# A change to a kernel

A Trainium2 kernel in Tile for eight cores. Each change is traced through the code before it is run; then its result is given, and at the end why.

## The inputs

From the reference program:

~~~python
kernel_name = 'mk_hybrid_d1_jaxref_r4_1cff83'
~~~

The reference program's inputs, by name, type and shape, before any split over the cores:

~~~text
L0_attn_a_x: bfloat16 [8, 1024, 256]
L0_attn_a_Wq: bfloat16 [256, 256]
L0_attn_a_Wk: bfloat16 [256, 256]
L0_attn_a_Wv: bfloat16 [256, 256]
L0_attn_a_Wo: bfloat16 [256, 256]
L0_attn_b_Wq: bfloat16 [256, 256]
L0_attn_b_bq: bfloat16 [256]
L0_attn_b_Wk: bfloat16 [256, 256]
L0_attn_b_bk: bfloat16 [256]
L0_attn_b_Wv: bfloat16 [256, 256]
L0_attn_b_bv: bfloat16 [256]
L0_attn_b_Wo: bfloat16 [256, 256]
L0_attn_b_bo: bfloat16 [256]
L0_ffn_wf: bfloat16 [256, 256]
L0_ffn_uf: bfloat16 [256, 256]
L0_ffn_bf: bfloat16 [256]
L0_ffn_wi: bfloat16 [256, 256]
L0_ffn_ui: bfloat16 [256, 256]
L0_ffn_bi: bfloat16 [256]
L0_ffn_wc: bfloat16 [256, 256]
L0_ffn_uc: bfloat16 [256, 256]
L0_ffn_bc: bfloat16 [256]
L0_ffn_wo: bfloat16 [256, 256]
L0_ffn_uo: bfloat16 [256, 256]
L0_ffn_bo: bfloat16 [256]
L0_ffn_in_c: bfloat16 [256]
~~~

## The kernel

This version passes the check below.

~~~python
from contextlib import ExitStack
import ml_dtypes
import numpy as np
from concourse import bass, mybir
from concourse.two_stream_order import TwoStreamOrderEnforcer
BF = mybir.dt.bfloat16
F32 = mybir.dt.float32
ACT = mybir.ActivationFunctionType
ALU = mybir.AluOpType
P = 128
NT = 8
JT = 4
H = 16
PTB = 10
LEAD = 4
UNITS = [(0, 2), (2, 2), (4, 2), (6, 1), (7, 1)]
NU = len(UNITS)
def input_shard_spec():
    return {"L0_attn_a_x": (("core_a", "core_b", "hbm"), None, None)}
def bf(a):
    return np.asarray(a, np.float32).astype(ml_dtypes.bfloat16)
def tables():
    p = np.arange(P)
    parts = {}
    parts["tri"] = (np.arange(P)[None, :] >= p[:, None]).astype(np.float32)
    parts["blk"] = (p[:, None] // 16 == np.arange(136)[None, :] // 17).astype(np.float32)
    slopes = (np.float32(2.0 ** (-8.0 / H)) ** np.arange(1, H + 1, dtype=np.float32)).astype(np.float32)
    hi = bf(slopes).astype(np.float32)
    mid = bf(slopes - hi).astype(np.float32)
    t = np.arange(1024)
    part = [(t // 256) * 256, t % 256]
    posq = np.zeros((P, 1024), np.float32)
    posk = np.zeros((P, 1024), np.float32)
    cq = np.zeros((P, 4), np.float32)
    ck = np.zeros((P, 4), np.float32)
    for h in range(H):
        r, tt = 32 * (h % 4) + 16, h // 4
        cq[r:r + 4, tt] = ck[r + 4:r + 8, tt] = [hi[h], hi[h], mid[h], mid[h]]
        ck[r + 8, tt] = 1.0
        for i in range(4):
            posk[r + i] = part[i % 2]
            posq[r + 4 + i] = -part[i % 2]
    parts["posq"] = posq
    parts["posk"] = posk
    parts["neg"] = np.where(np.arange(P)[None, :] >= p[:, None], 0.0, -30000.0)
    col = {}
    n = 0
    for k, v in parts.items():
        col[k] = (n, n + v.shape[1])
        n += v.shape[1]
    tb = bf(np.concatenate(list(parts.values()), 1))
    f = np.zeros((P, 24), np.float32)
    f[:, 16:20] = cq
    f[:, 20:24] = ck
    for h in range(8):
        f[:, h] = p // 16 == h
    for g in range(4):
        f[:, 8 + g] = p // 32 == g
    f[:, 13] = -0.5
    return tb, col, f
def chunks(n):
    return [(a, min(n, a + 2)) for a in range(0, n, 2)]
def kernel(tc, ins, outs):
    nc = tc.nc
    out = outs[0]
    I = {k[3:]: v for k, v in ins.items()}
    with ExitStack() as es:
        cst = es.enter_context(tc.sbuf_pool(name="cst", bufs=1))
        w1 = es.enter_context(tc.sbuf_pool(name="w1", bufs=1))
        qk = es.enter_context(tc.sbuf_pool(name="qk", bufs=2))
        wk = es.enter_context(tc.sbuf_pool(name="wk", bufs=2))
        w3 = es.enter_context(tc.sbuf_pool(name="w3", bufs=4))
        pacc = es.enter_context(tc.psum_pool(name="pacc", bufs=1))
        pff = es.enter_context(tc.psum_pool(name="pff", bufs=2))
        ppj = es.enter_context(tc.psum_pool(name="ppj", bufs=1))
        psb = es.enter_context(tc.psum_pool(name="psb", bufs=4))
        X = cst.tile([P, NT, 256], BF, name="X")
        xin = I["attn_a_x"][0].rearrange("(j p) d -> p j d", p=P)
        tb_np, tcol, tf_np = tables()
        TB = cst.tile([P, tb_np.shape[1]], BF, name="TB")
        TF = cst.tile([P, 24], F32, name="TF")
        IDT = cst.tile([P, P], BF, name="IDT")
        tb_d = nc.inline_tensor(tb_np, name="tb_table")
        tf_d = nc.inline_tensor(tf_np, name="tf_table")
        id_d = nc.inline_tensor(bf(np.eye(P)), name="id_table")
        W = {}
        warm = cst.tile([P, 1], F32, name="warm")
        nc.vector.memset(warm[:], 0.0)
        nc.scalar.activation(warm[:], warm[:], ACT.Softplus)
        FN = ("wc", "wf", "wi", "wo", "uc", "uf", "ui", "uo")
        QX0 = qk.tile([P, 2, 8, 512], BF, name="qk")
        FW = qk.tile([P, 8, 2, 256], BF, name="qk")
        def load_w(eng, n):
            if n[:4] == "ffn_":
                W[n] = FW[:, FN.index(n[4:])]
            else:
                W[n] = cst.tile([P, 2, 256], BF, name="W_" + n)[:]
            eng.dma_start(out=W[n], in_=I[n].rearrange("(e p) d -> p e d", p=P))
        nc.sync.dma_start(out=X[:, 0:2, :], in_=xin[:, 0:2, :])
        nc.scalar.dma_start(out=TF[:], in_=tf_d[:])
        nc.sync.dma_start(out=X[:, 2:4, :], in_=xin[:, 2:4, :])
        nc.scalar.dma_start(out=IDT[:], in_=id_d[:])
        load_w(nc.scalar, "attn_a_Wq")
        load_w(nc.sync, "attn_a_Wk")
        load_w(nc.sync, "attn_a_Wv")
        load_w(nc.sync, "attn_a_Wo")
        nc.sync.dma_start(out=TB[:], in_=tb_d[:])
        for n in FN:
            load_w(nc.sync, "ffn_" + n)
        nc.sync.dma_start(out=X[:, 4:8, :], in_=xin[:, 4:8, :])
        BG = cst.tile([P, 4, 2], BF, name="BG")
        W255 = cst.tile([P, 4, 2], BF, name="W255")
        ROWS = cst.tile([P, 2, 256], BF, name="ROWS")
        for k, n in enumerate(("bc", "bf", "bi", "bo")):
            nc.sync.dma_start(out=BG[:, k, :], in_=I["ffn_" + n].rearrange("(c p) -> p c", p=P))
        C0 = cst.tile([P, 2], BF, name="C0")
        nc.sync.dma_start(out=C0[:], in_=I["ffn_in_c"].rearrange("(c p) -> p c", p=P))
        row = {}
        def load_row(n):
            row[n] = ROWS[:, len(row), :]
            nc.sync.dma_start(out=row[n][0:1, :], in_=I[n].rearrange("(o d) -> o d", o=1))
        ones = cst.tile([P, P], BF, name="ones")
        VB = cst.tile([P, NT, H, 17], BF, name="VB")
        ones1 = cst.tile([P, 1], BF, name="ones1")
        WKP = cst.tile([P, 2, H, 32], BF, name="WKP")
        WQP = cst.tile([P, 2, H, 32], BF, name="WQP")
        BQK = cst.tile([P, 8], BF, name="BQK")
        SQK = cst.tile([P, 8], F32, name="SQK")
        def late_memsets():
            nc.gpsimd.memset(ROWS[:], 0.0)
            nc.gpsimd.memset(ones[:], 0.0)
            nc.gpsimd.memset(ones[0:1, :], 1.0)
            nc.gpsimd.memset(BQK[:], 0.0)
            nc.gpsimd.memset(ones1[:], 1.0)
            nc.gpsimd.memset(WQP[:], 0.0)
            nc.gpsimd.memset(WKP[:], 0.0)
            nc.gpsimd.memset(VB[:, :, :, 16:17], 1.0)
        def late_loads():
            for n in ("Wq", "Wk", "Wv", "Wo"):
                load_w(nc.sync, "attn_b_" + n)
            for n in ("bv", "bo"):
                load_row("attn_b_" + n)
            for k, n in enumerate(("bq", "bk")):
                for h in range(4):
                    nc.sync.dma_start(out=BQK[32 * h:32 * h + 16, 4 * k:4 * k + 4], in_=I["attn_b_" + n].rearrange("(t h d) -> h d t", h=4, d=16)[h])
        def T(n, rows=P):
            a, b = tcol[n]
            return TB[0:rows, a:b]
        ident = IDT[:]
        RXT = [cst.tile([P, JT, 256], BF, name=f"RXT{p}") for p in range(4)]
        HR = [cst.tile([P, JT, 256], BF, name=f"HR{p}") for p in range(2)]
        GR = [cst.tile([P, 8, n, 256], BF, name=f"GR{t}") for t, n in UNITS]
        SCR = [g[:].rearrange("p b j d -> p (b j d)")[:, 1024 * k:1024 * k + 1024] for g in GR[0:2] for k in range(4)]
        mm = nc.tensor.matmul
        WT = {}
        def trans_w(names, dst, scales, eng, pool, tag):
            ps = pool.tile([P, 2, 2, 256], BF, name=tag)
            for k, n in enumerate(names):
                for dc in range(2):
                    for eh in range(2):
                        nc.tensor.transpose(ps[:, k, dc, eh * P:(eh + 1) * P], W[n][:, eh, dc * P:(dc + 1) * P], ident)
            for k in range(len(names)):
                if eng == "act":
                    nc.scalar.activation(dst(k), ps[:, k], ACT.Copy, scale=scales[k])
                else:
                    nc.vector.tensor_scalar(dst(k), ps[:, k], scales[k], None, ALU.mult)
        AT_W = cst.tile([P, 4, 2, 256], BF, name="AT_W")
        last_pow = [None]
        last_ln = [None]
        def behind(ins):
            return tc.issue_after(ins.ins) if ins is not None else ExitStack()
        last_mm = [None]
        def layernorm(src, dst, tag, after=True):
            n = src.shape[1]
            st = w3.tile([P, n, 6], F32, name=tag + "st")
            mv = w3.tile([P, n, 2], F32, name=tag + "mv")
            rs = w3.tile([P, n], F32, name=tag + "rs")
            for j in range(n):
                nc.vector.bn_stats(st[:, j, :], src[:, j, :])
                nc.vector.bn_aggr(mv[:, j, :], st[:, j, :])
            ve = w3.tile([P, n], F32, name=tag + "ve")
            nc.vector.tensor_scalar(ve[:], mv[:, :, 1], 1e-5, None, ALU.add)
            with behind(cc.triggers[-1] if cc.triggers and after else None):
                last_pow[0] = nc.gpsimd.tensor_tensor(rs[:], ve[:], TF[:, 13:14].to_broadcast([P, n]), ALU.pow)
            for j in range(n):
                last_ln[0] = nc.vector.tensor_scalar(dst[:, j, :], src[:, j, 0:dst.shape[2]], mv[:, j, 0:1], rs[:, j:j + 1], ALU.subtract, ALU.mult)
        def copy(eng, o, i):
            if eng == "act":
                nc.scalar.activation(o, i, ACT.Copy)
            else:
                nc.vector.tensor_copy(o, i)
        def transpose_piece(src, eng, name, pool, tag):
            n = src.shape[1]
            ps = pool.tile([P, 2, n, P], BF, name=tag)
            o = (w1 if name == "oT" else wk).tile([P, 2, n, P], BF, name=name)
            for a, b in chunks(n):
                for j in range(a, b):
                    for dc in range(2):
                        nc.tensor.transpose(ps[:, dc, j, :], src[:, j, dc * P:(dc + 1) * P], ident)
                copy(eng, o[:, :, a:b, :], ps[:, :, a:b, :])
            return o
        def ln_T(src, eng, tag, pool, ptag, after=True):
            n = src.shape[1]
            xh = w1.tile([P, n, 256], BF, name=tag + "xh")
            w = 256
            if tag == "f":
                w = 255
                nc.vector.memset(xh[:, :, 255:256], 1.0)
            for a, b in chunks(n):
                layernorm(src[:, a:b, :], xh[:, a:b, 0:w], tag, after)
            return transpose_piece(xh, eng, tag + "xT", pool, ptag)
        X1 = cst.tile([P, NT, 256], BF, name="X1")
        VA = cst.tile([P, NT, H, 17], BF, name="VA")
        SM = [cst.tile([P, 2, 136], BF, name=f"SM{c}") for c in range(NT)]
        SA = [None, None]
        last_sp = []
        def a_prep(p):
            xT = ln_T(X[:, 4 * p:4 * p + 4, :], "dve", "a", *((psb, "sb") if p else (ppj, "pj")), False)
            if p == 0:
                trans_w(["attn_a_Wq", "attn_a_Wk"], lambda k: AT_W[:, k], [1.0, 1.0], "act", psb, "sb")
            qf, kf = (SCR[3 * p + k].rearrange("p (u c) -> p u c", u=2) for k in range(2))
            sp = [SCR[6 + k].rearrange("p (u c) -> p u c", u=2) for k in range(2)]
            QX = QX0 if p == 0 else qk.tile([P, 2, 8, 512], BF, name="qk")
            kt = SCR[3 * p + 2].rearrange("p (j d) -> p j d", j=JT)
            def proj(w, tokens, consume):
                def fill(o, u):
                    if tokens:
                        for jj in range(2):
                            for dc in range(2):
                                last_mm[0] = mm(o[:, jj * 256:(jj + 1) * 256], xT[:, dc, 2 * u + jj, :], AT_W[:, w, dc], start=dc == 0, stop=dc == 1)
                    else:
                        for dc in range(2):
                            last_mm[0] = mm(o, AT_W[:, w, dc, u * P:(u + 1) * P], xT[:, dc], start=dc == 0, stop=dc == 1)
                for u in range(2):
                    ps = psb.tile([P, 1, 512], F32, name="sb")
                    fill(ps[:, 0], u)
                    consume(slice(u, u + 1), ps[:])
            sps = {}
            for w in (0, 1):
                sps[w] = sp[w]
                proj(w, False, lambda sl, ps: nc.scalar.activation(sps[w][:, sl], ps, ACT.Softplus))
                if w == 0:
                    nc.vector.tensor_scalar(qf, sps[0], 1e-6, None, ALU.add)
                    for h in range(4):
                        nc.vector.tensor_scalar(QX[:, :, h, :], sps[0], 1e-6, TF[:, h:h + 1], ALU.add, ALU.mult)
                else:
                    nc.vector.tensor_scalar(kf, sps[1], 1e-6, None, ALU.add)
            if p == 0:
                with tc.issue_after(last_mm[0].ins):
                    trans_w(["attn_a_Wv", "attn_a_Wo"], lambda k: AT_W[:, 2 + k], [1.0, 1.0], "act", psb, "sb")
            kts = sp[1]
            proj(1, True, lambda sl, ps: last_sp.append(nc.scalar.activation(kts[:, sl], ps, ACT.Softplus)))
            nc.vector.tensor_scalar(kt.rearrange("p (u a) d -> p u (a d)", u=2), kts, 1e-6, None, ALU.add)
            va = VA[:, 4 * p:4 * p + 4, :, 0:16].rearrange("p (u a) h d -> p u (a h) d", u=2)
            proj(2, True, lambda sl, ps: nc.scalar.activation(va[:, sl], ps.rearrange("p u (a d) -> p u a d", d=16), ACT.Copy))
            for h in range(4, 8):
                nc.vector.tensor_scalar(QX[:, :, h, :], sps[0], 1e-6, TF[:, h:h + 1], ALU.add, ALU.mult)
            ot = wk.tile([P, JT, 256], BF, name="ot")
            SA[p] = (qf, kf, QX, kt, ot)
        def a_state(p):
            qf, kf, QX, kt, ot = SA[p]
            for j in range(JT):
                c = 4 * p + j
                if c == NT - 1:
                    break
                st = ppj.tile([P, 2, 136], F32, name="pj")
                for g in range(2):
                    mm(st[:, g, :], kt[:, j, g * P:(g + 1) * P], VA[:, c, 8 * g:8 * g + 8, :], start=True, stop=c == 0)
                    if c > 0:
                        mm(st[:, g, :], ident, SM[c - 1][:, g, :], start=False, stop=True)
                nc.vector.tensor_tensor(SM[c][:], st[:], T("blk").unsqueeze(1).broadcast_to([P, 2, 136]), ALU.mult)
        def a_loop(p, j):
            qf, kf, QX, kt, ot = SA[p]
            c = 4 * p + j
            AM = wk.tile([P, 2, 8, P], BF, name="AM")
            for k in range(4):
                g, hs = k // 2, slice(4 * (k % 2), 4 * (k % 2) + 4)
                ps = psb.tile([P, 4, P], F32, name="sb")
                last_mm[0] = mm(ps[:], kf[:, g, j * P:(j + 1) * P], QX[:, g, hs, j * P:(j + 1) * P])
                if k % 2 == 0:
                    nc.vector.tensor_tensor(AM[:, g, hs], ps[:], T("tri").unsqueeze(1).broadcast_to([P, 4, P]), ALU.mult)
                else:
                    nc.scalar.activation(AM[:, g, hs], ps[:], ACT.Copy)
                    nc.gpsimd.affine_select(AM[:, g, hs], AM[:, g, hs], pattern=[[0, 4], [1, P]], compare_op=ALU.is_ge, fill=0.0, base=0, channel_multiplier=-1)
            acc = pacc.tile([P, H, 17], F32, name="acc")
            first = True
            if c > 0:
                for g in range(2):
                    mm(acc[:, 8 * g:8 * g + 8, :], qf[:, g, j * P:(j + 1) * P], SM[c - 1][:, g, :], start=first, stop=False, skip_group_check=True)
                    first = False
            for h in range(H):
                mm(acc[:, h, :], AM[:, h // 8, h % 8, :], VA[:, c, h, :], start=first, stop=h == H - 1, skip_group_check=True)
                first = False
            accs = w3.tile([P, H, 17], F32, name="accs")
            nc.scalar.activation(accs[:], acc[:], ACT.Copy)
            den = w3.tile([P, H, 1], F32, name="den")
            nc.vector.tensor_scalar(den[:], accs[:, :, 16:17], 1e-6, None, ALU.add)
            rec = w3.tile([P, H, 1], F32, name="rec")
            nc.vector.reciprocal(rec[:], den[:])
            nc.gpsimd.tensor_tensor(ot[:, j, :].rearrange("p (h d) -> p h d", h=H), accs[:, :, 0:16], rec[:].broadcast_to([P, H, 16]), ALU.mult)
        def a_out(p, q):
            ot = SA[p][4]
            oT = transpose_piece(ot[:, 2 * q:2 * q + 2, :], "act", "oT", ppj, "pj")
            ps = ppj.tile([P, 2, 256], F32, name="pj")
            for jj in range(2):
                for dc in range(2):
                    mm(ps[:, jj], oT[:, dc, jj, :], AT_W[:, 3, dc], start=dc == 0, stop=dc == 1)
            a = 4 * p + 2 * q
            nc.vector.tensor_tensor(X1[:, a:a + 2, :], ps[:], X[:, a:a + 2, :], ALU.add)
            exchange(RXT[p][:, 2 * q:2 * q + 2, :], X1[:, a:a + 2, :], sems[2 * p + q])
        WG = cst.tile([P, 2, 768], BF, name="WG")
        UG = cst.tile([P, 2, 768], BF, name="UG")
        WOT = cst.tile([P, 2, 256], BF, name="WOT")
        UOT = cst.tile([P, 2, 256], BF, name="UOT")
        C2 = cst.tile([P, 2, 64], BF, name="C2")
        def ffn_fold():
            nc.gpsimd.tensor_copy(W255[:], FW[:, 0:4, :, 255])
            nc.gpsimd.tensor_tensor(FW[:, 0:4], FW[:, 0:4], W255[:].unsqueeze(3).broadcast_to([P, 4, 2, 256]), ALU.subtract)
            nc.gpsimd.tensor_copy(FW[:, 0:4, :, 255], BG[:])
        def ffn_weights():
            views = [("ffn_wc", WG[:, :, 0:256], 1.0), ("ffn_wf", WG[:, :, 256:512], 0.5),
                     ("ffn_wi", WG[:, :, 512:768], 0.5), ("ffn_uc", UG[:, :, 0:256], 0.5),
                     ("ffn_uf", UG[:, :, 256:512], 0.25), ("ffn_ui", UG[:, :, 512:768], 0.25),
                     ("ffn_wo", WOT[:], 1.0), ("ffn_uo", UOT[:], 0.5)]
            for a in range(0, 8, 2):
                vs = views[a:a + 2]
                trans_w([v[0] for v in vs], lambda k: vs[k][1], [v[2] for v in vs], "act", pff, "ff")
            nc.vector.tensor_scalar(C2[:], C0[:].unsqueeze(2).broadcast_to([P, 2, 64]), 2.0, None, ALU.mult)
        def attn_b_weights():
            nc.gpsimd.tensor_scalar(WQP[:, :, :, 0:16], W["attn_b_Wq"].rearrange("p c (h d) -> p c h d", h=H), 0.25, None, ALU.mult)
            nc.gpsimd.tensor_copy(WKP[:, :, :, 0:16], W["attn_b_Wk"].rearrange("p c (h d) -> p c h d", h=H))
            nc.gpsimd.tensor_scalar(SQK[:, 0:4], BQK[:, 0:4], 0.25, None, ALU.mult)
            nc.gpsimd.tensor_copy(SQK[:, 4:8], BQK[:, 4:8])
            nc.gpsimd.tensor_tensor(SQK[:], SQK[:], TF[:, 16:24], ALU.add)
        def ffn_in(src, last):
            return ln_T(src, "dve", "f", *((ppj, "pj") if last else (pff, "ff")))
        def ffn(src, last, after=None, RX=None):
            n = src.shape[1]
            m = 16 * n
            n = src.shape[1]
            RX = RX or ffn_in(src, last)
            G = w3.tile([P, 8, m], BF, name="G")
            nc.vector.tensor_copy(G[:, 0:2], C2[:, :, 0:m])
            for b in range(8):
                if last:
                    ps = psb.tile([P, 6, m], F32, name="sb")[:]
                else:
                    ps = pff.tile([P, 6, m], F32, name="ff")[:]
                for ch in range(6):
                    for dc in range(2):
                        mm(ps[:, ch, :].rearrange("p (j i) -> p j i", j=n), WG[:, dc, ch * P:(ch + 1) * P], RX[:, dc, :, 16 * b:16 * b + 16], start=ch == 0 and dc == 0, stop=False, skip_group_check=True)
                for dc in range(2):
                    for ch in range(6):
                        mm(ps[:, ch, :], UG[:, dc, ch * P:(ch + 1) * P], G[:, dc, :], start=False, stop=ch == 5 and dc == 1, skip_group_check=True)
                with behind(after if b == 0 else None):
                    nc.scalar.activation(G[:, 2:8], ps, ACT.Tanh)
                AB = w3.tile([P, 4, m], BF, name="AB")
                nc.vector.scalar_tensor_tensor(AB[:], G[:, 4:8], 1.0, G[:, 0:4], ALU.add, ALU.mult)
                G = w3.tile([P, 8, m], BF, name="G")
                nc.vector.scalar_tensor_tensor(G[:, 0:2], AB[:, 0:2], 0.5, AB[:, 2:4], ALU.mult, ALU.add)
            def tail(done, after=None):
                CB = w1.tile([P, 2, n, 8, 16], BF, name="CB")
                with behind(after):
                    nc.vector.tensor_copy(CB[:].rearrange("p c j b i -> p (c j) b i"), G[:, 0:2].rearrange("p c (j i) -> p (c j) i", j=n).unsqueeze(2).broadcast_to([P, 2 * n, 8, 16]))
                h = w1.tile([P, n, 256], BF, name="fh")
                for a, b in chunks(n):
                    ps = psb.tile([P, b - a, 256], F32, name="sb") if last else pff.tile([P, b - a, 256], F32, name="ff")
                    for j in range(a, b):
                        for dc in range(2):
                            mm(ps[:, j - a], RX[:, dc, j, :], WOT[:, dc], start=j == a and dc == 0, stop=False, skip_group_check=True)
                    for j in range(a, b):
                        for dc in range(2):
                            mm(ps[:, j - a], CB[:, dc, j].rearrange("p b i -> p (b i)"), UOT[:, dc], start=False, stop=j == b - 1 and dc == 1, skip_group_check=True)
                    nc.scalar.activation(h[:, a:b, :], ps[:], ACT.Tanh)
                    done(a, h[:, a:b, :])
            return tail
        X2 = cst.tile([P, NT, 256], BF, name="X2")
        X3 = X
        KP = [None, None]
        SB = [None, None]
        def b_prep(p):
            xT = ln_T(X2[:, 4 * p:4 * p + 4, :], "dve", "a", *((pff, "ff") if p else (ppj, "pj")))
            pos = [TB[:, tcol[n][0] + 512 * p:tcol[n][0] + 512 * p + 512] for n in ("posq", "posk")]
            KP[p] = qk.tile([P, 4, 4, 512], BF, name="qk")
            QT = wk.tile([P, 4, 512], BF, name="QT")
            KT = w1.tile([P, 4, 512], BF, name="KT")
            ob = wk.tile([P, JT, 256], BF, name="ot")
            SB[p] = (QT, ob)
            def unit():
                if p == 0:
                    return tuple(psb.tile([P, 512], F32, name="sb")[:] for _ in range(2))
                return tuple(pff.tile([P, 512], F32, name="ff")[:] for _ in range(2))
            def qkunit(o, wp, k, tt, dst):
                for dc in range(2):
                    mm(o, wp[:, dc, 4 * tt:4 * tt + 4, :].rearrange("p h d -> p (h d)"), xT[:, dc], start=dc == 0, stop=dc == 1)
                nc.vector.scalar_tensor_tensor(dst, o, SQK[:, 4 * k + tt:4 * k + tt + 1], pos[k], ALU.add, ALU.add)
            def part(tt):
                k, q = unit()
                qkunit(k, WKP, 1, tt, KT[:, tt])
                qkunit(q, WQP, 0, tt, QT[:, tt])
                for g in range(4):
                    if g == 3:
                        nc.scalar.activation(KP[p][:, tt, g, :], KT[:, tt], ACT.Copy, scale=TF[:, 8 + g:9 + g])
                    else:
                        nc.vector.tensor_scalar(KP[p][:, tt, g, :], KT[:, tt], TF[:, 8 + g:9 + g], None, ALU.mult)
            def vpart():
                for u, o in enumerate(unit()):
                    mm(o.rearrange("p (a d) -> p a d", a=2), ones[:], row["attn_b_bv"].unsqueeze(1).broadcast_to([P, 2, 256]), start=True, stop=False, skip_group_check=True)
                    for jj in range(2):
                        for dc in range(2):
                            mm(o[:, jj * 256:(jj + 1) * 256], xT[:, dc, 2 * u + jj, :], W["attn_b_Wv"][:, dc], start=False, stop=jj == 1 and dc == 1, skip_group_check=True)
                    a = 4 * p + 2 * u
                    copy("act" if u else "dve", VB[:, a:a + 2, :, 0:16], o.rearrange("p (a h d) -> p a h d", a=2, h=H))
            return [vpart] + [lambda tt=tt: part(tt) for tt in range(4)]
        order = TwoStreamOrderEnforcer(tc, min_lead=LEAD)
        RALL = cst.tile([P, NT, H, 1], F32, name="RALL")
        GOOD = cst.tile([P, 16], BF, name="GOOD")
        GALL = cst.tile([P, 8, 16], BF, name="GALL")
        FLAG = cst.tile([1, 1], mybir.dt.int32, name="FLAG")
        def b_check():
            lim = w3.tile([P, 2], F32, name="lim", bufs=1)
            r = RALL[:].rearrange("p j h o -> p (j h o)")
            nc.vector.tensor_reduce(lim[:, 0:1], r, mybir.AxisListType.X, ALU.max)
            nc.vector.tensor_reduce(lim[:, 1:2], r, mybir.AxisListType.X, ALU.min)
            nc.vector.tensor_scalar(lim[:, 0:1], lim[:, 0:1], 1e30, None, ALU.is_le)
            nc.vector.tensor_scalar(GOOD[:], lim[:, 1:2].broadcast_to([P, 16]), 1e-30, lim[:, 0:1], ALU.is_ge, ALU.mult)
        def b_flag():
            ps = ppj.tile([1, 8], F32, name="pj")
            mm(ps[:], ones1[:], GALL[:, :, 0], start=True, stop=True)
            n = w3.tile([1, 1], F32, name="ngood", bufs=1)
            nc.vector.tensor_reduce(n[:], ps[:], mybir.AxisListType.X, ALU.add)
            nc.vector.tensor_copy(FLAG[:], n[:])
        def b_rowmax(p):
            QT, ob = SB[p]
            for hg in range(4):
                for j in range(JT):
                    Z = w3.tile([P, P], BF, name="Z", bufs=2)
                    nc.vector.memset(Z[:], 0.0)
                    for h in range(4):
                        mx = w3.tile([P, 2], F32, name="mx", bufs=2)
                        for kp in range(p + 1):
                            n = 512 if kp < p else P * (j + 1)
                            ps = psb.tile([P, 512], F32, name="sb")
                            mm(ps[:, 0:n], QT[:, hg, j * P:(j + 1) * P], KP[kp][:, hg, h, 0:n], start=True, stop=kp < p)
                            if kp == p:
                                mm(ps[:, n - P:n], T("neg"), ident, start=False, stop=True)
                            nc.vector.tensor_reduce(mx[:, kp:kp + 1], ps[:, 0:n], mybir.AxisListType.X, ALU.max)
                        if p:
                            nc.vector.tensor_tensor(mx[:, 0:1], mx[:, 0:1], mx[:, 1:2], ALU.max)
                        nc.vector.tensor_scalar(Z[:, 32 * h + 24:32 * h + 25], mx[:, 0:1], -1.0, None, ALU.mult)
                    ps = psb.tile([P, P], BF, name="sb")
                    nc.tensor.transpose(ps[:], Z[:], ident)
                    nc.vector.tensor_tensor(QT[:, hg, j * P:(j + 1) * P], QT[:, hg, j * P:(j + 1) * P], ps[:], ALU.add)
        def b_loop(t0, n, hgs=range(4), ordered=True, after={}):
            p, j0 = divmod(t0, 4)
            QT, ob = SB[p]
            for hg in hgs:
                acc = pacc.tile([P, n, 4, 17], F32, name="acc")
                first = True
                if n == 2:
                    items = [(kt, h, 2, 0) for kt in range(t0 + 1) for h in (0, 2)] + [(t0 + 1, 0, 4, P)]
                else:
                    items = [(kt, 0, 4, 0) for kt in range(t0 + 1)]
                for kt, h0, nh, qs in items:
                    nq = P * n - qs
                    ps = psb.tile([P, nh, nq], F32, name="sb")
                    PT = w3.tile([P, nh, nq], BF, name="PT", bufs=PTB)
                    lead, trail = [], []
                    pem = 2 - h0 if kt >= t0 and hg == 0 else 0
                    for h in range(nh):
                        lead.append(mm(ps[:, h], KP[kt // 4][:, hg, h0 + h, (kt % 4) * P:(kt % 4 + 1) * P], QT[:, hg, P * j0 + qs:P * (j0 + n)], start=True, stop=h >= pem))
                        if h < pem:
                            lead.append(mm(ps[:, h, 0:P], ident, T("neg"), start=False, stop=True))
                    if ordered:
                        order.add_leading(lead)
                    nc.scalar.activation(PT[:], ps[:], ACT.Exp)
                    if kt >= t0 and pem < nh:
                        m = pem
                        with behind(after.get(hg, {}).get("pool")):
                            nc.gpsimd.affine_select(PT[:, m:, 0:P], PT[:, m:, 0:P], pattern=[[0, nh - m], [1, P]], compare_op=ALU.is_ge, fill=0.0, base=0, channel_multiplier=-1)
                    for h in range(nh):
                        for c in range(nq // P):
                            trail.append(mm(acc[:, c + qs // P, h0 + h, :], PT[:, h, c * P:(c + 1) * P], VB[:, kt, 4 * hg + h0 + h, :], start=first, stop=False, skip_group_check=True))
                            first = False
                    if ordered:
                        order.add_trailing(trail)
                rec = RALL[:, t0:t0 + n, 4 * hg:4 * hg + 4, :]
                with tc.high_priority():
                    with behind(after.get(hg, {}).get("dve")):
                        nc.vector.reciprocal(rec, acc[:, :, :, 16:17])
                    nc.vector.tensor_tensor(ob[:, j0:j0 + n, 64 * hg:64 * hg + 64].rearrange("p j (h d) -> p j h d", h=4), acc[:, :, :, 0:16], rec.broadcast_to([P, n, 4, 16]), ALU.mult)
        def b_out(t0, n):
            p, j0 = divmod(t0, 4)
            QT, ob = SB[p]
            ps = ppj.tile([P, 2, n, P], BF, name="pj")
            oT = wk.tile([P, 2, n, P], BF, name="oTb")
            for dc in range(2):
                for j in range(n):
                    nc.tensor.transpose(ps[:, dc, j, :], ob[:, j0 + j, dc * P:(dc + 1) * P], ident)
            last = nc.vector.tensor_copy(oT[:], ps[:])
            ps = ppj.tile([P, n, 256], F32, name="pj")
            mm(ps[:], ones[:], row["attn_b_bo"].unsqueeze(1).broadcast_to([P, n, 256]), start=True, stop=False, skip_group_check=True)
            for j in range(n):
                for dc in range(2):
                    mm(ps[:, j], oT[:, dc, j, :], W["attn_b_Wo"][:, dc], start=False, stop=j == n - 1 and dc == 1, skip_group_check=True)
            nc.vector.tensor_tensor(X3[:, t0:t0 + n, :], ps[:], X2[:, t0:t0 + n, :], ALU.add)
            exchange(RXT[2 + p][:, j0:j0 + n, :], X3[:, t0:t0 + n, :], sems[8 + UNITS.index((t0, n))])
            return last
        cc, sems = None, None
        stores = []
        PAT = "R (S i) f -> S (R i) f"
        def exchange(dst, src, sem):
            inc = cc.remote_dma_broadcast_einops(dst.rearrange("p j d -> p (j d)"), src.rearrange("p j d -> p (j d)"), remote_sem=sem, rearrange=PAT, sizes={"i": 16})
            cc.wait_inc(sem, inc, acquire=[dst])
        def ret(p):
            def done(a, h):
                q = a // 2
                exchange(HR[p][:, a:a + 2, :], h, sems[4 + 2 * p + q])
                t = 4 * p + a
                nc.vector.tensor_tensor(X2[:, t:t + 2, :], X1[:, t:t + 2, :], HR[p][:, a:a + 2, :], ALU.add)
            return done
        def final(base):
            def done(a, h):
                t = base + a
                n = h.shape[1]
                k = UNITS.index((t, n))
                ob = wk.tile([P, n, 256], BF, name="fo")
                nc.vector.tensor_tensor(ob[:], h, RXT[2 + t // 4][:, t % 4:t % 4 + n], ALU.add)
                g = GR[k]
                sem = sems[8 + NU + k]
                o = ob[:].rearrange("p j d -> p (j d)")
                inc = cc.remote_dma_broadcast_einops(g[:].rearrange("p b j d -> p b (j d)"), o, remote_sem=sem, repeat="R (b i) f -> S (R i) b f", sizes={"i": 16})
                cc.wait_inc(sem, inc, acquire=[g[:]])
                for j in range(n):
                    dst = out[:, P * (t + j):P * (t + j + 1), :].rearrange("b t d -> t b d")
                    stores.append(nc.sync.dma_start(out=dst, in_=g[:, :, j, :]))
            return done
        with tc.collective(replica_groups=[list(range(8))],
                           shared_outs=[t[:] for t in RXT + HR + GR + [GALL]], sems=9 + 2 * NU) as cc:
            sems = list(cc.sems)
            a_prep(0)
            with tc.issue_after(last_pow[0].ins):
                nc.gpsimd.memset(VA[:, :, :, 16:17], 1.0)
                late_memsets()
            a_state(0)
            for j in range(JT):
                a_loop(0, j)
                if j == 2:
                    loop_mm = last_mm[0]
                if j % 2:
                    a_out(0, j // 2)
            late_loads()
            ffn_fold()
            with tc.issue_after(loop_mm.ins):
                ffn_weights()
            RX = ffn_in(RXT[0][:], False)
            a_prep(1)
            tail = ffn(RXT[0][:], False, last_sp[-1], RX)
            a_state(1)
            for j in range(JT):
                a_loop(1, j)
                if j == 1:
                    a_out(1, 0)
            a_out(1, 1)
            tail(ret(0))
            attn_b_weights()
            tail = ffn(RXT[1][:], False)
            parts = b_prep(0)
            parts[0]()
            parts[1]()
            b_loop(0, 2, [0])
            for hg in range(1, 4):
                parts[hg + 1]()
                b_loop(0, 2, [hg])
            tail(ret(1))
            for part in b_prep(1):
                part()
            b_out(0, 2)
            b_loop(2, 2)
            b_out(2, 2)
            tail = ffn(RXT[2][:], False)
            b_loop(4, 2)
            b_out(4, 2)
            fin = final(0)
            def fin0(a, h):
                if a:
                    b_loop(6, 1)
                    b_out(6, 1)
                    tails.append(ffn(RXT[3][:, 0:3, :], False))
                    pows.append((last_ln[0], last_pow[0]))
                fin(a, h)
            tails, pows = [], []
            tail(fin0)
            b_loop(7, 1, after={1: {"dve": pows[0][0], "pool": pows[0][1]}})
            with tc.issue_after(b_out(7, 1).ins):
                b_check()
            inc = cc.remote_dma_broadcast_einops(GALL[:], GOOD[:], remote_sem=sems[8 + 2 * NU], repeat="R p f -> S p R f")
            cc.wait_inc(sems[8 + 2 * NU], inc, acquire=[GALL[:]])
            tails.append(ffn(RXT[3][:, 3:4, :], True))
            tails[0](final(4), last_ln[0])
            tails[1](final(7))
            b_flag()
        with tc.issue_after(stores[NT - 2].ins):
            flag = nc.values_load(FLAG[0:1, 0:1], engines=mybir.ALL_ENGINES, min_val=0, max_val=1024)
        with tc.If(flag < 1024, name="guard"):
            with tc.collective(replica_groups=[list(range(8))],
                               shared_outs=[t[:] for t in RXT[2:] + GR], sems=2 * NU) as cc:
                sems = [None] * 8 + list(cc.sems)
                for p in range(2):
                    b_rowmax(p)
                for u in UNITS:
                    b_loop(*u, ordered=False)
                    b_out(*u)
                ffn(RXT[2][:], False)(final(0))
                ffn(RXT[3][:, 0:3, :], False)(final(4))
                ffn(RXT[3][:, 3:4, :], False)(final(7))
~~~

## The check

Each version is built for the chip and then run in the instruction-level simulator with its race detector on. The run must end, and the outputs must be finite and agree with the reference within bounds. A version can fail by a data race, a semaphore race, a deadlock, NaN or inf, wrong values, a read of memory that it has not written, or a refusal by the build. The simulator fills memory that was never written with NaN and refuses most reads of bytes that still belong to an earlier tile. Tile gives a tile its slot at its first write; tiles of one tag take their slots in the order in which the code first writes them, while other ready work may be reordered; a deadlock over slots is found when the kernel is built.

## Change 1, to the kernel above

~~~diff
--- before.py
+++ after.py
@@ -339,29 +339,42 @@
             m = 16 * n
             n = src.shape[1]
             RX = RX or ffn_in(src, last)
-            G = w3.tile([P, 8, m], BF, name="G")
-            nc.vector.tensor_copy(G[:, 0:2], C2[:, :, 0:m])
+            def gates():
+                if last:
+                    t = [w3.tile([P, 4, 1, m], BF, name=f"Gh{d}") for d in range(2)]
+                    return t, lambda d: t[d][:, 0, 0]
+                t = [w3.tile([P, 4, 2, m], BF, name="G")]
+                return t, lambda d: t[0][:, 0, d]
+            S, c2 = gates()
+            nd = 2 // len(S)
+            for d, g in enumerate(S):
+                nc.vector.tensor_copy(g[:, 0], C2[:, nd * d:nd * d + nd, 0:m])
             for b in range(8):
                 if last:
-                    ps = psb.tile([P, 6, m], F32, name="sb")[:]
+                    ps = [psb.tile([P, 3, 1, m], F32, name="sb") for d in range(2)]
                 else:
-                    ps = pff.tile([P, 6, m], F32, name="ff")[:]
-                for ch in range(6):
+                    ps = [pff.tile([P, 3, 2, m], F32, name="ff")]
+                for d, o in enumerate(ps):
                     for dc in range(2):
-                        mm(ps[:, ch, :].rearrange("p (j i) -> p j i", j=n), WG[:, dc, ch * P:(ch + 1) * P], RX[:, dc, :, 16 * b:16 * b + 16], start=ch == 0 and dc == 0, stop=False, skip_group_check=True)
+                        for k in range(3):
+                            for e in range(nd):
+                                ch = 2 * k + nd * d + e
+                                mm(o[:, k, e].rearrange("p (j i) -> p j i", j=n), WG[:, dc, ch * P:(ch + 1) * P], RX[:, dc, :, 16 * b:16 * b + 16], start=dc == 0 and k == 0 and e == 0, stop=False, skip_group_check=True)
                 for dc in range(2):
-                    for ch in range(6):
-                        mm(ps[:, ch, :], UG[:, dc, ch * P:(ch + 1) * P], G[:, dc, :], start=False, stop=ch == 5 and dc == 1, skip_group_check=True)
-                with behind(after if b == 0 else None):
-                    nc.scalar.activation(G[:, 2:8], ps, ACT.Tanh)
-                AB = w3.tile([P, 4, m], BF, name="AB")
-                nc.vector.scalar_tensor_tensor(AB[:], G[:, 4:8], 1.0, G[:, 0:4], ALU.add, ALU.mult)
-                G = w3.tile([P, 8, m], BF, name="G")
-                nc.vector.scalar_tensor_tensor(G[:, 0:2], AB[:, 0:2], 0.5, AB[:, 2:4], ALU.mult, ALU.add)
-            def tail(done, after=None):
-                CB = w1.tile([P, 2, n, 8, 16], BF, name="CB")
-                with behind(after):
-                    nc.vector.tensor_copy(CB[:].rearrange("p c j b i -> p (c j) b i"), G[:, 0:2].rearrange("p c (j i) -> p (c j) i", j=n).unsqueeze(2).broadcast_to([P, 2 * n, 8, 16]))
+                    for d, o in enumerate(ps):
+                        for k in range(3):
+                            for e in range(nd):
+                                ch = 2 * k + nd * d + e
+                                mm(o[:, k, e], UG[:, dc, ch * P:(ch + 1) * P], c2(dc), start=False, stop=dc == 1 and k == 2 and e == nd - 1, skip_group_check=True)
+                N, cn = gates()
+                for g, o, q in zip(S, ps, N):
+                    with behind(after if b == 0 else None):
+                        nc.scalar.activation(g[:, 1:4], o[:], ACT.Tanh)
+                    AB = w3.tile([P, 2, nd, m], BF, name="AB" + "h" * last, bufs=4)
+                    nc.vector.scalar_tensor_tensor(AB[:], g[:, 2:4], 1.0, g[:, 0:2], ALU.add, ALU.mult)
+                    nc.vector.scalar_tensor_tensor(q[:, 0], AB[:, 0], 0.5, AB[:, 1], ALU.mult, ALU.add)
+                S, c2 = N, cn
+            def tail(done):
                 h = w1.tile([P, n, 256], BF, name="fh")
                 for a, b in chunks(n):
                     ps = psb.tile([P, b - a, 256], F32, name="sb") if last else pff.tile([P, b - a, 256], F32, name="ff")
@@ -370,7 +383,7 @@
                             mm(ps[:, j - a], RX[:, dc, j, :], WOT[:, dc], start=j == a and dc == 0, stop=False, skip_group_check=True)
                     for j in range(a, b):
                         for dc in range(2):
-                            mm(ps[:, j - a], CB[:, dc, j].rearrange("p b i -> p (b i)"), UOT[:, dc], start=False, stop=j == b - 1 and dc == 1, skip_group_check=True)
+                            mm(ps[:, j - a], c2(dc)[:, 16 * j:16 * j + 16].unsqueeze(1).broadcast_to([P, 8, 16]), UOT[:, dc], start=False, stop=j == b - 1 and dc == 1, skip_group_check=True)
                     nc.scalar.activation(h[:, a:b, :], ps[:], ACT.Tanh)
                     done(a, h[:, a:b, :])
             return tail
@@ -597,7 +610,7 @@
             inc = cc.remote_dma_broadcast_einops(GALL[:], GOOD[:], remote_sem=sems[8 + 2 * NU], repeat="R p f -> S p R f")
             cc.wait_inc(sems[8 + 2 * NU], inc, acquire=[GALL[:]])
             tails.append(ffn(RXT[3][:, 3:4, :], True))
-            tails[0](final(4), last_ln[0])
+            tails[0](final(4))
             tails[1](final(7))
             b_flag()
         with tc.issue_after(stores[NT - 2].ins):
~~~

### Trace

1. Hunks, in order.
   - In `ffn`, the `G` tile [P,8,m] becomes `gates()`: one [P,4,2,m] tile `G` when not `last`, or two [P,4,1,m] tiles `Gh0`/`Gh1` when `last`.
   - PSUM: one `ff` tile [P,3,2,m] in `pff`, or two `sb` tiles [P,3,1,m] in `psb` per step. Matmul order becomes dc outer, then gate k, then half e.
   - With `last`, the activation and the two `scalar_tensor_tensor` run per half. Tag `AB` becomes [P,2,nd,m], with `ABh` for `last`.
   - `tail` loses `CB` (w1) and its `after`. UOT's stationary operand becomes a zero-step view of the cell state.
   - The call `tails[0](final(4), last_ln[0])` loses its second argument.

2. Shapes at the start.
   - Not last, m=64: `S` has one tile and `nd = 2 // len(S)` = 2. `g[:, 0]` is [P,2,64] and `C2[:, 0:2, 0:64]` is [P,2,64].
   - With three blocks, m=48.
   - Last, m=16: two tiles, nd=1; `g[:, 0]` is [P,1,16] and `C2[:, d:d+1, 0:16]` matches.
   - The accessor `c2(d)` gives `t[0][:, 0, d]` [P,64] or `t[d][:, 0, 0]` [P,16]. Each lambda closes over the `t` of its own `gates()` call, so late binding does not mix steps.

3. Does the channel map still pick the right gate? WG columns are wc 0:256, wf 256:512, wi 512:768, so ch 0-1 is wc, 2-3 wf, 4-5 wi. `ch = 2 * k + nd * d + e`:
   - Not last, d=0: (k,e)=(0,0)→0, (0,1)→1, (1,0)→2, up to (2,1)→5.
   - Last: d=0 gives 0, 2, 4 and d=1 gives 1, 3, 5.

   All six channels appear once per dc, and each half holds its own c, f and i columns.

4. Gate arithmetic. Before: `G[:,0:2]` state, 2:4 candidate, 4:6 f, 6:8 i. Now index 0 is state, and `g[:, 1:4]` takes tanh of k=0,1,2, which is candidate, f, i. `AB = (g[:,2:4]+1)*g[:,0:2]` gives (f+1)·c in `AB[:,0]` and (i+1)·candidate in `AB[:,1]`. Then `q[:, 0] = 0.5*AB[:,0] + AB[:,1]`. The formula and dtypes match the removed lines, elementwise per half. Splitting halves is legal because the coupling between halves is only in the matmuls, which read both `c2(0)` and `c2(1)`.

5. PSUM bits. An `ff` tile is 3*2*64*4 = 1536 bytes, one bank. Start is set at dc=0, k=0, e=0, the first matmul written to that tile. The Trainium skill's PSUM page says such a matmul clears the bits of the whole bank over the written quadrants, and later ones overwrite where the bit is clear and add where it is set. So dc=0 for the other five channels overwrites, dc=1 adds, and the UG matmuls add. No second start occurs in the tile.
   - Last: two tiles, each 3*16*4 = 192 bytes, each in its own bank, each with its own start in the `d` loop.
   - Stop falls on dc=1, k=2, e=nd-1, the final write of each tile in dc→d→k→e order.
   - Does ScalarE reading half 0 collide with TensorE writing half 1? They are separate tiles and so separate banks. The same tile's read follows its writes by tracked dependency.

6. Slots of `psb` (4) with the doubled use in the last `ffn`.
   - Step 0 takes two slots, step 1 takes two, and step 2 needs those of step 0, freed by its two Tanh reads.
   - Step 0's Tanh needs only its own matmuls and `S`, not step 2. No cycle arises.
   - The tiles of `b_loop(7, 1)` come earlier in code, and their `PT` activations free them without needing this ffn.
   - `tails[1]` takes one `sb` tile after all eight steps. PSUM totals stay 1+2+1+4 = 8 banks.

7. Slots of `G`, `Gh`, `AB`. Each ffn makes nine gate tiles of each tag it uses, over that tag's four slots. In step b only `S` and `N` are live: `N` is first written by the last vector instruction of the step, and `S` is last read just before, when `AB` is formed. The tail holds the ninth tile until its UOT matmuls.
   - Is a held tile in the way of a later ffn? `tail(fin0)`: chunks are (0,2) and (2,4), and `done` at a=2 runs after the second chunk's matmuls and Tanh are written, so the new ffn inside it follows all reads of the old state.
   - `tails[0]` holds one `G` slot while the last ffn uses only `Gh0`/`Gh1`.
   - `tail` of RXT[0] is finished by `tail(ret(0))` before `ffn(RXT[1])`; RXT[1]'s by `tail(ret(1))` before `ffn(RXT[2])`. At most one `G` slot is parked.
   - The guard block calls each tail at once.

8. Written before read? The initial state writes `g[:, 0]`; Tanh writes 1:4; AB reads 0:4. The last `N` has only index 0 written, and the tail reads only `c2(dc)`, which is index 0. In `last`, both `q[:, 0]` of the zip are written, so `c2(0)` and `c2(1)` exist.

9. Space. `G` stays 1024 bytes and `AB` 512. New are `Gh0`/`Gh1` 4*128 each and `ABh` 4*64: 1280 bytes. Removed is `CB`, 2*4*128*2 = 2048 bytes. The plain sum falls.

10. Tail operand. `c2(dc)[:, 16*j:16*j+16].unsqueeze(1).broadcast_to([P, 8, 16])` has 128 columns b-major, i-minor, exactly the order in which CB was flattened. Slice j selects the j-th 16 columns, as `(j i)` did. The output rows are 128, matching `ps[:, j - a]` [P,256]. Is a zero-step, two-free-dim stationary operand legal?
   - Every other `lhsT` in the code is a flat run, so nothing printed proves the builder accepts it.
   - The Trainium skill's SBUF page describes an operand as a start address with step/count pairs, and reports stationary bf16 reads with a later dim of its own step. The encoding has room for it, and a read may repeat addresses.
   - Moving operands with zero step already occur (`row["attn_b_bo"].unsqueeze(1).broadcast_to`).
   - The skill gives no rule that refuses a zero step for weights. The builder's own check on `lhsT` rank is not shown, so a residual build risk remains.

11. Vector and scalar operands. `g[:, 2:4]` and `AB[:]` have three free dims, contiguous in the tile. Existing `tensor_tensor` on [P,n,4,16] and ACT copies into `VB[:, a:a+2, :, 0:16]` carry three non-mergeable free dims. PSUM is only the Tanh input, and no GpSimd operand appears.

12. Removed waits. `behind(after)` around the CB copy only ordered one vector instruction behind a layernorm. CB's data dependency is replaced by the matmul's own dependency on `q[:, 0]`. All remaining `tail` calls pass one argument, and `pows` still uses `last_ln`. `c2` in `tail` is the closed-over name of `ffn`, rebound per step to `cn` by `S, c2 = N, cn`; after b=7 it is the final state, and each `ffn` call has its own cell.

13. Weighing. Values, bits, slots and lifetimes trace to agreement. The riskiest new access is the zero-step stationary read of the cell state in `tail`. Its data is closed by `q[:, 0]` being written before `S, c2 = N, cn`, and its shape by 8*16 = 128. The forecast is a pass, with a build refusal of that operand as the main alternative.

Verdict before the run: it passes the check (chance of passing: 82 in 100).

### Result

The version was refused by the build.

~~~text
AssertionError: matmul: the stationary operand (lhsT) lowers to [[512, 128], [0, 8], [1, 16]], which must be a [K, M] pattern with exactly one free dimension (got 3 dims including the partition dim); slice or rearrange lhsT so its free dims merge (the compiler back end: "RHS AP can only have one free dimension")
~~~

## Trying a fix

Step 10 named this operand and its build risk. The message's `[512, 128]` is the partition dim of a 4*2*64-element `G` row; `[0, 8]` and `[1, 16]` come from `.unsqueeze(1).broadcast_to([P, 8, 16])` in `tail`. They cannot merge, so 128 real columns per block are needed, for both halves.

~~~diff
--- before.py
+++ after.py
@@ -376,4 +376,7 @@
                 S, c2 = N, cn
             def tail(done):
+                CB = w1.tile([P, 2, n, 8, 16], BF, name="CB")
+                for d in range(2):
+                    nc.vector.tensor_copy(CB[:, d], c2(d).rearrange("p (j i) -> p j i", j=n).unsqueeze(2).broadcast_to([P, n, 8, 16]))
                 h = w1.tile([P, n, 256], BF, name="fh")
                 for a, b in chunks(n):
@@ -384,5 +387,5 @@
                     for j in range(a, b):
                         for dc in range(2):
-                            mm(ps[:, j - a], c2(dc)[:, 16 * j:16 * j + 16].unsqueeze(1).broadcast_to([P, 8, 16]), UOT[:, dc], start=False, stop=j == b - 1 and dc == 1, skip_group_check=True)
+                            mm(ps[:, j - a], CB[:, dc, j].rearrange("p b i -> p (b i)"), UOT[:, dc], start=False, stop=j == b - 1 and dc == 1, skip_group_check=True)
                     nc.scalar.activation(h[:, a:b, :], ps[:], ACT.Tanh)
                     done(a, h[:, a:b, :])
~~~

`CB[:, dc, j]` is contiguous, so its 8*16 columns merge into one free dimension of 128; the zero step moves to a VectorE input. `CB` returns with 2048 bytes, leaving the total 1280 bytes above the passing kernel; a hand count of the tiles reaches about 206000 bytes per partition, under 208 KiB. One `CB` slot is enough, since tails follow one another. The split gate path has not yet been simulated, which is the main risk. Chance of passing: 87 in 100.

The patched version passed the check.

The run confirms that the build accepts the flattened `CB` and that values, slots and space pass the check; the patched version was not run on a chip. The patch cures the fault for the check. It gives up one part of the change, the removal of `CB` and its vector copy, while the split gates and the dropped `after` stay.

## Why change 1 failed

The message states the rule: a stationary operand must have exactly one free dimension. Two dimensions like `[0, 8]` and `[1, 16]` merge only when the outer step equals the inner step times the inner count, and a step of 0 never does that here, although the column count is right.

Before the change, the repeat was materialised in `CB`. Its last two dimensions, [16, 8] and [1, 16], merge under `rearrange("p b i -> p (b i)")`.

On a chip. The build refuses this version, so no program exists and nothing reaches a chip.

The trace in hindsight. Step 10 picked the right operand and noted that "Every other `lhsT` in the code is a flat run", yet argued that "The encoding has room for it" and kept only a residual build risk. That carried the general operand description, and moving operands such as `row["attn_b_bo"].unsqueeze(1).broadcast_to`, over to the stationary one. The SBUF page's stationary read with a step of one row does not show that the builder accepts two free dimensions that fail to merge.

The printed code held the contrast: moving operands keep several dimensions (`RX[:, dc, :, 16 * b:16 * b + 16]`), while `wp[:, dc, 4 * tt:4 * tt + 4, :]` and `CB` are flattened by `rearrange` for the stationary side. Removing a copy whose only reader was a stationary operand should have raised the risk well above a residual.

Step 11 also errs: `VB[:, a:a+2, :, 0:16]` does not have three non-mergeable free dims. Its outer step 16*17 = 272 merges with the head step 17, leaving two.

Two further slips do not bear on the refusal. The matmul order of step 1 does not hold with `last`: there the half is `d`, and the `WG` loop runs `d` outside `dc`. In step 7, with `last`, the new `Gh0` is first written by the last vector instruction of the first half, not of the step.

Step 13 repeats the error of step 10: it closes the operand's shape by 8*16 = 128, which settles the number of columns but not the number of free dimensions.

To carry over. When a change replaces a materialised copy by a broadcast view as a matmul's `lhsT`, lower the view to step/count pairs and check that its free dimensions merge into one; a multi-dimensional moving operand is no evidence for the stationary one.
